# A change to a kernel

A Trainium2 kernel in Tile for eight cores. Each change is traced through the code before it is run; then its result is given, and at the end why.

## The reference

~~~python
import numpy as np
import jax
import jax.numpy as jnp
def _softmax(x, axis=-1):
    return jax.nn.softmax(x, axis=axis)
def _gelu(x):
    return jax.nn.gelu(x, approximate=True)
def _silu(x):
    return jax.nn.silu(x)
def _sigmoid(x):
    return jax.nn.sigmoid(x)
def _layernorm(x, axis=-1, eps=1e-05):
    m = jnp.mean(x, axis=axis, keepdims=True)
    v = jnp.var(x, axis=axis, keepdims=True)
    return (x - m) / jnp.sqrt(v + eps)
def _scatter_add(tgt, idx, src, axis=0):
    return tgt.at[idx].add(src)
def _segment_sum(src, seg, n):
    return jax.ops.segment_sum(src, seg, n)
kernel_name = 'mk_adj_resnorm_d2_adj_r2_eb3365'
def setup_float32(seed: int=0):
    np.random.seed(seed)
    _w = jnp.asarray
    def _rec_inputs():
        import jax
        import jax.numpy as jnp
        _gk = jax.random.key(0)
        x = 1.071e-05 + 0.05001 * jax.random.normal(jax.random.fold_in(_gk, 1), (3072, 128), jnp.float32)
        _a = jax.random.bernoulli(jax.random.fold_in(_gk, 2), 0.00520833, (3072, 3072))
        _a = jnp.logical_or(_a, jnp.eye(3072, dtype=bool))
        _af = _a.astype(jnp.float32)
        _af = _af * jax.random.uniform(jax.random.fold_in(_gk, 3), (3072, 3072), jnp.float32, 0.05, 0.00016276)
        adj = _af
        return (x, adj)
    x, adj = _rec_inputs()
    def _L0_gnn_setup():
        import jax, jax.numpy as jnp
        import numpy as np
        N = 3072
        H = 128
        HEADS = 2
        BLOCKS = 2
        TOPK = 3
        key = jax.random.key(0)
        ks = jax.random.split(key, 10)
        s = 0.05
        hidden = jax.random.normal(ks[0], (N, H), jnp.float32) * s
        A_Global = jax.random.uniform(ks[1], (N, N), jnp.float32) * (1.0 / N)
        w_h = jax.random.normal(ks[2], (3 * H, H), jnp.float32) * s
        w_hf = jax.random.normal(ks[3], (2 * H, H), jnp.float32) * s
        wq = jax.random.normal(ks[4], (BLOCKS, H, H), jnp.float32) * s
        wk = jax.random.normal(ks[5], (BLOCKS, H, H), jnp.float32) * s
        wv = jax.random.normal(ks[6], (BLOCKS, H, H), jnp.float32) * s
        ffn_w = jax.random.normal(ks[7], (BLOCKS, H, H), jnp.float32) * s
        ffn_b = jax.random.normal(ks[8], (BLOCKS, H), jnp.float32) * s
        return {'hidden': hidden, 'A_Global': A_Global, 'w_h': w_h, 'w_hf': w_hf, 'wq': wq, 'wk': wk, 'wv': wv, 'ffn_w': ffn_w, 'ffn_b': ffn_b}
    _L0_gnn_all = _L0_gnn_setup()
    _L0_gnn_in = {k: v for k, v in _L0_gnn_all.items() if k in ('w_h', 'w_hf', 'wq', 'wk', 'wv', 'ffn_w', 'ffn_b')}
    del _L0_gnn_all
    def _L1_gnn_setup():
        import jax, jax.numpy as jnp
        import numpy as np
        N, D_IN, D_HID, D_OUT, K = (5000, 128, 128, 128, 3)
        def cheb_conv(x, L, W, b):
            Tx0 = x
            out = Tx0 @ W[0]
            Tx1 = L @ x
            out = out + Tx1 @ W[1]
            for k in range(2, W.shape[0]):
                Tx2 = 2.0 * (L @ Tx1) - Tx0
                out = out + Tx2 @ W[k]
                Tx0, Tx1 = (Tx1, Tx2)
            return out + b
        key = jax.random.key(0)
        ks = jax.random.split(key, 4)
        x = jax.random.normal(ks[0], (N, D_IN), dtype=jnp.float32)
        L = jax.random.normal(ks[1], (N, N), dtype=jnp.float32) / jnp.sqrt(jnp.float32(N))
        W0 = jax.random.normal(ks[2], (K, D_IN, D_HID), dtype=jnp.float32) / jnp.sqrt(jnp.float32(D_IN))
        b0 = jnp.zeros((D_HID,), dtype=jnp.float32)
        W1 = jax.random.normal(ks[3], (K, D_HID, D_OUT), dtype=jnp.float32) / jnp.sqrt(jnp.float32(D_HID))
        b1 = jnp.zeros((D_OUT,), dtype=jnp.float32)
        return {'x': x, 'L': L, 'W0': W0, 'b0': b0, 'W1': W1, 'b1': b1}
    _L1_gnn_all = _L1_gnn_setup()
    _L1_gnn_in = {k: v for k, v in _L1_gnn_all.items() if k in ('W0', 'b0', 'W1', 'b1')}
    del _L1_gnn_all
    return {'x': x, 'adj': adj, 'L0_gnn_w_h': _L0_gnn_in['w_h'], 'L0_gnn_w_hf': _L0_gnn_in['w_hf'], 'L0_gnn_wq': _L0_gnn_in['wq'], 'L0_gnn_wk': _L0_gnn_in['wk'], 'L0_gnn_wv': _L0_gnn_in['wv'], 'L0_gnn_ffn_w': _L0_gnn_in['ffn_w'], 'L0_gnn_ffn_b': _L0_gnn_in['ffn_b'], 'L1_gnn_W0': _L1_gnn_in['W0'], 'L1_gnn_b0': _L1_gnn_in['b0'], 'L1_gnn_W1': _L1_gnn_in['W1'], 'L1_gnn_b1': _L1_gnn_in['b1']}
def reference_float32(x, adj, L0_gnn_w_h, L0_gnn_w_hf, L0_gnn_wq, L0_gnn_wk, L0_gnn_wv, L0_gnn_ffn_w, L0_gnn_ffn_b, L1_gnn_W0, L1_gnn_b0, L1_gnn_W1, L1_gnn_b1):
    import jax
    import jax.numpy as jnp
    def _L0_gnn_ref(hidden, A_Global, w_h, w_hf, wq, wk, wv, ffn_w, ffn_b):
        import jax, jax.numpy as jnp
        import numpy as np
        N = 3072
        H = 128
        HEADS = 2
        BLOCKS = 2
        TOPK = 3
        dh = H // HEADS
        corr = hidden @ hidden.T
        corr = corr / jnp.linalg.norm(corr, axis=1, keepdims=True)
        A = A_Global + corr
        hw = hidden @ w_h.T
        h0, h1, h2 = jnp.split(hw, 3, axis=-1)
        f = A @ h0 @ w_hf.T
        f0, f1 = jnp.split(f, 2, axis=-1)
        x = h2 + jax.nn.relu(f0 + h1) * f1
        def split_heads(z):
            return z.reshape(N, HEADS, dh).transpose(1, 0, 2)
        for b in range(BLOCKS):
            q = split_heads(x @ wq[b].T)
            k = split_heads(x @ wk[b].T)
            v = split_heads(x @ wv[b].T)
            score = jnp.tanh(jnp.einsum('hnd,hmd->hnm', q, k))
            att = jnp.einsum('hnm,hmd->hnd', score, v)
            att = att.transpose(1, 0, 2).reshape(N, H)
            x = x + jax.nn.relu(att @ ffn_w[b].T + ffn_b[b])
        fenzi = x @ x.T
        fl = jnp.sqrt(jnp.sum(x * x + 1e-06, axis=1, keepdims=True))
        cos_sim = jax.nn.softmax(fenzi / (fl @ fl.T), axis=-1)
        top_v, top_i = jax.lax.top_k(cos_sim, TOPK)
        cw = jax.nn.softmax(top_v, axis=-1)
        neighbor_sess = jnp.sum(cw[..., None] * x[top_i], axis=1)
        return neighbor_sess
    def _L1_gnn_ref(x, L, W0, b0, W1, b1):
        import jax, jax.numpy as jnp
        import numpy as np
        N, D_IN, D_HID, D_OUT, K = (5000, 128, 128, 128, 3)
        def cheb_conv(x, L, W, b):
            Tx0 = x
            out = Tx0 @ W[0]
            Tx1 = L @ x
            out = out + Tx1 @ W[1]
            for k in range(2, W.shape[0]):
                Tx2 = 2.0 * (L @ Tx1) - Tx0
                out = out + Tx2 @ W[k]
                Tx0, Tx1 = (Tx1, Tx2)
            return out + b
        h = jax.nn.elu(cheb_conv(x, L, W0, b0))
        h = jax.nn.elu(cheb_conv(h, L, W1, b1))
        return h
    x = _layernorm(x + _L0_gnn_ref(x, adj, L0_gnn_w_h, L0_gnn_w_hf, L0_gnn_wq, L0_gnn_wk, L0_gnn_wv, L0_gnn_ffn_w, L0_gnn_ffn_b), axis=-1)
    x = _layernorm(x + _L1_gnn_ref(x, adj, L1_gnn_W0, L1_gnn_b0, L1_gnn_W1, L1_gnn_b1), axis=-1)
    return x
_drawn_inputs = setup_float32
def setup_float32(seed=0):
    import zlib
    import numpy as np
    out = dict(_drawn_inputs(seed))
    spreads = {'L1_gnn_b0': (0.0, 0.1), 'L1_gnn_b1': (0.0, 0.1)}
    factors = {}
    for name, (base, spread) in spreads.items():
        noise = np.random.default_rng([zlib.crc32(name.encode()), seed]).standard_normal(out[name].shape)
        drawn = base * np.exp(spread * noise) if base else spread * noise
        out[name] = jnp.asarray(drawn.astype(out[name].dtype))
    for name, factor in factors.items():
        out[name] = (out[name] * factor).astype(out[name].dtype)
    return out
def setup_inputs():
    return {k: jnp.asarray(v).astype(jnp.bfloat16) for k, v in setup_float32(0).items()}
def reference(**inputs):
    out = reference_float32(**{k: v.astype(jnp.float32) for k, v in inputs.items()})
    return jax.tree.map(lambda v: v.astype(jnp.bfloat16), out)
~~~

## The kernel

This version passes the check below. Parts that the changes do not touch are left out, as marked.

~~~python
import concourse.bass as bass
from concourse import mybir
from concourse.masks import make_identity
BF = mybir.dt.bfloat16
F32 = mybir.dt.float32
ACT = mybir.ActivationFunctionType
ALU = mybir.AluOpType
R, T, P = 8, 3, 128
GROUPS = [list(range(8))]
ORDER = [(0, 0), (0, 1), (1, 0), (1, 1), (0, 2), (1, 2), (2, 0), (2, 1), (2, 2)]
ORDERED = {mybir.EngineType.PE, mybir.EngineType.Activation, mybir.EngineType.DVE, mybir.EngineType.Pool}
def input_shard_spec():
    return {"adj": (("core_a", "core_b", "hbm"), None)}
def kernel(tc, ins, outs):
    nc = tc.nc
    out = outs[0]
    with (
        tc.sbuf_pool(name="const", bufs=1) as cp,
        tc.sbuf_pool(name="work", bufs=2) as wp,
        tc.psum_pool(name="psum", bufs=2) as pp,
        tc.tile_pool(name="dram", bufs=1, space=bass.MemoryType.DRAM) as dp,
    ):
        Body(tc, nc, ins, out, cp, wp, pp, dp).run()
class Body:
    def __init__(self, tc, nc, ins, out, cp, wp, pp, dp):
        self.tc, self.nc, self.ins, self.out = tc, nc, ins, out
        self.cp, self.wp, self.pp, self.dp = cp, wp, pp, dp
    def c(self, shape, dt, name):
        return self.cp.tile(shape, dt, name=name, tag=name)
    def w(self, shape, dt, name, bufs=2):
        return self.wp.tile(shape, dt, name=name, tag=name, bufs=bufs)
    def bank(self, k, shape, dt, name):
        self.nps = getattr(self, "nps", 0) + 1
        return self.pp.tile(shape, dt, name=f"{name}_{self.nps}", tag=f"ps{self.nps}", bufs=1, offset=2048 * k)
    def big(self, shape, dt, name):
        self.kb = (getattr(self, "kb", -1) + 1) % len(self.slots)
        return self.bank(2 * self.slots[self.kb], shape, dt, name)
    def rot(self, shape, dt, name):
        self.kr = (getattr(self, "kr", -1) + 1) % len(self.rots)
        return self.bank(self.rots[self.kr], shape, dt, name)
    def att_ps(self, shape, dt, name):
        return self.bank(6, shape, dt, name)
    def misc(self, shape, dt, name="misc"):
        self.kmm = (getattr(self, "kmm", -1) + 1) % len(self.miscs)
        return self.bank(self.miscs[self.kmm], shape, dt, name)
    def m1(self, shape, dt, name):
        if self.late:
            self.km = 13 - getattr(self, "km", 6)
            return self.bank(self.km, shape, dt, name)
        return self.misc(shape, dt, name)
    def warm(self, n, rhs, lhs=None):
        ps = self.att_ps([P, 512], F32, "warm")
        for _ in range(n):
            self.nc.tensor.matmul(ps[:, :rhs.shape[-1]], rhs[:, :P] if lhs is None else lhs, rhs, start=True, stop=True)
    def load(self):
        nc, ins = self.nc, self.ins
# ... lines 57 to 71 left out
        sy.dma_start(out=self.A[1][:], in_=adj[:, 1, :])
        for n in ("wk", "wv", "wq", "ffn_w"):
            self.nat[n] = self.c([P, 2, P], BF, "nat_" + n)
            if n == "ffn_w":
# ... lines 76 to 86 left out
    def consts(self):
# ... lines 88 to 92 left out
        self.wz = self.c([P, P], BF, "wz")
        nc.vector.memset(self.wz[:], 0.5)
        self.mhalf = self.c([P, 1], F32, "mhalf")
        nc.vector.memset(self.mhalf[:], -0.5)
        self.mone = self.c([P, 1], F32, "mone")
        nc.vector.memset(self.mone[:], -1.0)
        self.xe = self.c([P, P + 1], F32, "xe")
        nc.vector.memset(self.xe[:, P:], (1e-6 * P) ** 0.5)
        self.ones = self.c([2, P], BF, "ones")
        nc.vector.memset(self.ones[:], 1.0)
        iot = self.c([P, 24], mybir.dt.int32, "iot")
        nc.gpsimd.iota(iot[:], pattern=[[1, 24]], base=0, channel_multiplier=0)
        self.iota = self.c([P, 24], F32, "iota")
# ... lines 106 to 114 left out
        self.xl = self.c([P, T * P], BF, "xl")
        nc.scalar.copy(
            self.xl[:], self.xall[:].rearrange("p r t f -> p r (t f)")[:, bass.ds(pid, 1), :].rearrange("p o f -> p (o f)")
        )
    def setup(self):
        nc = self.nc
        V, S, PE = nc.vector, nc.scalar, nc.tensor
        G = self.att_ps([P, 512], F32, "G")
        for i in range(24):
            s = self.xall[:, i // 3, i % 3, :]
            PE.matmul(G[:, :P], s, s, start=(i == 0), stop=(i == 23))
        Gf = self.c([P, P], F32, "Gf")
        V.tensor_copy(Gf[:], G[:, :P])
        ps = self.rot([P, 3, P], BF, "xlps")
        for c in range(T):
            PE.transpose(ps[:, c, :], self.xl[:, c * P:(c + 1) * P], self.idb[:])
        xlT = self.c([P, 3, P], BF, "xlT")
        xlTf = self.c([P, 3, P], F32, "xlTf")
        S.copy(xlTf[:], ps[:])
        self.adj_quarter(0, 0)
        self.adj_quarter(0, 1)
        gx = self.rot([P, T * P], F32, "Gx")
        for c in range(T):
            PE.matmul(gx[:, c * P:(c + 1) * P], xlTf[:, c, :], Gf[:], start=True, stop=True)
        cn2 = self.c([P, T], F32, "cn2")
        rcn = self.c([P, T], F32, "rcn")
        for c in range(T):
            junk = self.w([P, P], F32, "junk")
            V.tensor_tensor_reduce(junk[:], gx[:, c * P:(c + 1) * P], self.xl[:, c * P:(c + 1) * P], 1.0, 0.0, ALU.mult, ALU.add, cn2[:, c:c + 1])
        nc.gpsimd.tensor_tensor(rcn[:], cn2[:], self.mhalf[:].to_broadcast([P, T]), ALU.pow)
        S.copy(xlT[:], ps[:])
        self.adj_quarter(0, 2)
        self.adj_quarter(0, 3)
        wps = self.rot([P, 4, P], BF, "wtps")
        for i, src in enumerate((self.whf[:, 0, :], self.whf[:, 1, :], self.wh[:, 1, :], self.wh[:, 2, :])):
            PE.transpose(wps[:, i, :], src, self.idb[:])
        wt = self.c([P, 4, P], BF, "wt")
        V.tensor_copy(wt[:], wps[:])
        self.xlT, self.wt = xlT, wt
        self.gxs = self.c([P, T, P], F32, "gxs")
        for c in range(T):
            S.mul(self.gxs[:, c, :], gx[:, c * P:(c + 1) * P], rcn[:, c:c + 1])
    def attw(self, b):
        nc, V = self.nc, self.nc.vector
        ps = self.rot([P, 3, P], BF, f"wt_{b}")
        for i, n in enumerate(("wk", "wv", "wq")):
            nc.tensor.transpose(ps[:, i, :], self.nat[n][:, b, :], self.idb[:])
        wqd = self.c([P, 2, 2, 64], BF, f"wqd{b}")
        wkd = self.c([P, 2, 2, 64], BF, f"wkd{b}")
        wv = self.c([P, P], BF, f"wv{b}")
        hd = [ps[:, i, :].rearrange("p (h d) -> p h d", h=2) for i in (0, 2)]
        for d in range(2):
            (V.tensor_copy if b else nc.scalar.copy)(wkd[:, :, d, :], hd[0])
        V.tensor_copy(wv[:], ps[:, 1, :])
        for d in range(2):
            V.tensor_copy(wqd[:, :, d, :], hd[1])
        self.wqd.append(wqd)
        self.wkd.append(wkd)
        self.wv.append(wv)
    def ffw(self):
        ps = self.rot([P, 2, P], BF, "ffps")
        for b in range(2):
            self.nc.tensor.transpose(ps[:, b, :], self.nat["ffn_w"][:, b, :], self.idb[:])
        ff = self.c([P, 2, P], F32, "ff")
        self.nc.vector.tensor_copy(ff[:], ps[:])
        self.ffT = [ff[:, b, :] for b in range(2)]
        yield
        ps = self.rot([P, 2], F32, "bbps")
        self.nc.tensor.matmul(ps[:, 0:1], self.bb[:], self.ones[0:1, 0:1], start=True, stop=True)
        self.nc.tensor.matmul(ps[:, 1:2], self.fb[:, 0, :], self.ones[0:1, 0:1], start=True, stop=True)
        self.b0T = self.c([P, 1], F32, "b0T")
        self.nc.vector.tensor_copy(self.b0T[:], ps[:, 0:1])
        self.nfb = self.c([P, 1], F32, "nfb")
        self.nc.vector.tensor_scalar(self.nfb[:], ps[:, 1:2], -1.0, None, ALU.mult)
        yield
        ps = self.rot([P, P], F32, "fbps")
        self.nc.tensor.matmul(ps[:], self.ones[0:1, :], self.fb[:, 1, :], start=True, stop=True)
        self.fbb = self.c([P, P], F32, "fbb")
        self.nfbb = self.c([P, P], F32, "nfbb")
        self.nc.vector.tensor_copy(self.fbb[:], ps[:])
        self.nc.vector.tensor_scalar(self.nfbb[:], ps[:], -1.0, None, ALU.mult)
        yield
        ctr = self.c([P, P], BF, "ctr")
        self.nc.gpsimd.tensor_scalar(ctr[:], self.idb[:], -1.0 / P, None, ALU.add)
        ps = self.rot([P, P], F32, "W2cps")
        self.nc.tensor.matmul(ps[:], ctr[:], self.W2x[0][:], start=True, stop=True)
        self.W2c = self.c([P, P], BF, "W2c")
        self.nc.vector.tensor_copy(self.W2c[:], ps[:])
        yield
    def adj_quarter(self, c, u):
        nc = self.nc
        A = self.A[c][:].rearrange("q (r p t) -> q r t p", r=R, t=T)
        if u == 0:
            self.adjT.append(self.c([P, R, T, P], BF, f"adjT{c}"))
        ps = self.rot([P, 2 * T, P], BF, "adjps")
        for i in range(2):
            for t in range(T):
                nc.tensor.transpose(ps[:, i * T + t, :], A[:, u * 2 + i, t, :], self.idb[:])
        dst = self.adjT[c][:, u * 2:u * 2 + 2, :, :].rearrange("p r t n -> p (r t) n")
        (nc.vector.tensor_copy if u % 2 and (c, u) != (2, 3) else nc.scalar.copy)(dst, ps[:])
    def y_part(self, c, hook=None):
        nc, PE = self.nc, self.nc.tensor
        Y = self.rot([P, P], F32, "Yps")
        for i in range(24):
            if i == 12 and hook:
                hook()
            if c == 0 and i == 12:
                Wps = self.rot([P, 2 * P], F32, "Wps")
                PE.matmul(Wps[:], self.wh[:, 0, :], self.wt[:, 0:2, :].rearrange("p a b -> p (a b)"), start=True, stop=True)
                self.Wf = self.c([P, 2 * P], F32, "Wf")
                nc.vector.tensor_copy(self.Wf[:], Wps[:])
            PE.matmul(Y[:], self.xall[:, i // T, i % T, :], self.adjT[c][:, i // T, i % T, :], start=(i == 0), stop=False)
        PE.matmul(Y[:], self.gxs[:, c, :], self.idf[:], start=False, stop=True)
        Yf = self.w([P, P], F32, "Yf")
        nc.vector.tensor_copy(Yf[:], Y[:])
        self.Yf[c] = Yf
    def f_part(self, c):
        nc, PE, V = self.nc, self.nc.tensor, self.nc.vector
        f0 = self.rot([P, P], F32, "f0")[:]
        f12 = self.rot([P, 2, P], F32, "f12")
        f1, f2 = f12[:, 0, :], f12[:, 1, :]
        PE.matmul(f0, self.wt[:, 2, :], self.xlT[:, c, :], start=True, stop=False)
        PE.matmul(f2, self.wt[:, 3, :], self.xlT[:, c, :], start=True, stop=True)
        PE.matmul(f0, self.Wf[:, :P], self.Yf[c][:], start=False, stop=True)
        r0 = self.w([P, P], F32, "r0")
        V.tensor_scalar(r0[:], f0, 0.0, None, ALU.max)
        PE.matmul(f1, self.Wf[:, P:], self.Yf[c][:], start=True, stop=True)
        t1 = self.w([P, P], F32, "t1")
        V.tensor_tensor(t1[:], r0[:], f1, ALU.mult)
        xh = self.w([P, P], BF, "xTh", bufs=3)
        V.tensor_tensor(xh[:], t1[:], f2, ALU.add)
        xT = self.c([P, P], F32, f"x0_{c}")
        V.tensor_tensor(xT[:], t1[:], f2, ALU.add)
        self.xT[c], self.xh[c] = xT, xh
    def send(self, dst, src, sem, pat):
        self.nsend += 1
        self.cc.remote_dma_broadcast_einops(dst, src, remote_sem=sem, repeat=pat, local_sem=self.s_loc)
        self.sent.append(src)
    def prepare(self, b, c):
        nc, V = self.nc, self.nc.vector
        xh = self.xh[c]
        kk = self.misc([P, 3 * P], F32, "kk")
        for h in range(2):
            nc.tensor.matmul(kk[:, h * P:(h + 1) * P], self.wkd[b][:, h, :, :].rearrange("p a d -> p (a d)"), xh[:], start=True, stop=True)
        nc.tensor.matmul(kk[:, 2 * P:], xh[:], self.wv[b][:], start=True, stop=True)
        kv = self.c([P, 3 * P], BF, f"kv{b}{c}")
        V.tensor_copy(kv[:], kk[:])
        self.send(self.KV[b][c][:], kv[:, :2 * P], self.s_kv[b][c], "R p f -> S p R f")
        self.cc.wait_inc(self.s_kv[b][c], 16, acquire=[self.KV[b][c][:]])
        self.send(self.VV[b][c][:], kv[:, 2 * P:], self.s_vv[b][c], "R p f -> S p R f")
        self.cc.wait_inc(self.s_vv[b][c], 16, acquire=[self.VV[b][c][:]])
        xlo = self.w([P, P], BF, "xTl")
        V.tensor_tensor(xlo[:], self.xT[c][:], xh[:], ALU.subtract)
        yield
        qps = self.misc([P, 2 * P], F32, "qps")
        for h in range(2):
            w = self.wqd[b][:, h, :, :].rearrange("p a d -> p (a d)")
            nc.tensor.matmul(qps[:, h * P:(h + 1) * P], w, xh[:], start=True, stop=False)
            nc.tensor.matmul(qps[:, h * P:(h + 1) * P], w, xlo[:], start=False, stop=True)
        QQ = self.c([P, 2 * P], BF, f"QQ{b}{c}")
        V.tensor_copy(QQ[:], qps[:])
        V.tensor_tensor(QQ[64:, :], qps[64:, :], QQ[64:, :], ALU.subtract)
        self.QQ[b, c] = QQ
        yield
    def epilogue(self, b, c, att):
        nc, V = self.nc, self.nc.vector
        last = (b, c) == (1, T - 1)
        cp = nc.scalar.copy if last else V.tensor_copy
        af = self.w([P, P], F32, "af")
        cp(af[:], att)
        if b == 0:
            xpb = self.w([P, P], F32, "xpb")
            V.tensor_scalar(xpb[:], self.xT[c][:], self.nfb[:], None, ALU.subtract)
        yield 2 if b else 3
        if last:
            self.km = 6
        ps = self.m1([P, P], F32, "aT")[:]
        nc.tensor.transpose(ps, af[:], self.idf[:])
        if last:
            yield 0
            z = self.m1([P, P], F32, "z")
            nc.tensor.matmul(z[:], self.ones[0:1, :], self.fb[:, b, :], start=True, stop=False)
        aT = self.w([P, P], F32, "aTs")
        cp(aT[:], ps)
        yield 2
        if not last:
            z = self.m1([P, P], F32, "z")
        if b == 0:
            nc.tensor.matmul(z[:], self.ffT[b], aT[:], start=True, stop=True)
            xh = self.w([P, P], BF, "xTh", bufs=3)
            V.scalar_tensor_tensor(xh[:], z[:], self.nfb[:], xpb[:], ALU.max, ALU.add)
            xT = self.c([P, P], F32, f"x1_{c}")
            V.scalar_tensor_tensor(xT[:], z[:], self.nfb[:], xpb[:], ALU.max, ALU.add)
            self.xT[c], self.xh[c] = xT, xh
            yield 2
            for _ in self.prepare(1, c):
# ... lines 311 to 315 left out
            if c < T - 1:
                V.tensor_tensor(xn[:], xp[:], self.fbb[:], ALU.add)
            else:
                V.tensor_copy(xn[:], xp[:])
            self.xN[c] = xn
            return
        x = self.xe[:, :P] if last else self.c([P, P], F32, f"x2_{c}")
        zm = self.w([P, P], F32, "zm")
        junk = self.w([P, P], F32, "junk")
# ... lines 325 to 329 left out
        if last:
# ... lines 331 to 336 left out
            nc.scalar.mul(xn[:], x[:], rfl[:])
        else:
            nc.tensor.matmul(z[:], aT[:], self.ffT[b], start=True, stop=True)
            V.tensor_tensor(zm[:], z[:], self.nfbb[:], ALU.max)
            yield 1
            V.tensor_tensor(x[:], zm[:], self.xN[c][:], ALU.add)
# ... lines 343 to 349 left out
        ps = self.m1([P, P], F32, "xnT")
# ... lines 351 to 354 left out
        hi, lo = (x[:] for x in self.XN[c])
        self.send(hi, xs[:, :P], self.s_xn[c][0], "R p f -> S p R f")
        self.cc.wait_inc(self.s_xn[c][0], 16, acquire=[hi])
        yield 1 if last else 0
        V.tensor_tensor(xs[:, P:], ps[:], xs[:, :P], ALU.subtract)
        self.xns[c] = xs
        self.send(lo, xs[:, P:], self.s_xn[c][1], "R p f -> S p R f")
        self.cc.wait_inc(self.s_xn[c][1], 16, acquire=[lo])
        self.xb.append(xb)
        for i in ((), (0, 1), (2,))[c]:
            self.send(self.XD[i * R * P:(i + 1) * R * P, :].rearrange("(r p) f -> r p f", r=R), self.xb[i][:], self.s_xd, "R p f -> S R p f")
        if last:
            self.cc.wait_inc(self.s_xd, 48, acquire=[self.XD[:, :]])
    def advance(self, g):
        d = next(g, None)
        if d is None:
            self.side.remove(g)
        else:
            self.due[g] = self.half + d
    def halfstep(self):
        self.half += 1
        while due := [g for g in self.side if self.due[g] <= self.half]:
            for g in due:
                self.advance(g)
    def score(self, un):
        nc = self.nc
        b, c, t, u = un
        sc = self.big([P, 4, 2, P], F32, "sc")
        for i in range(4):
            for h in range(2):
                nc.tensor.matmul(sc[:, i, h, :], self.KV[b][t][:, u * 4 + i, h * P:(h + 1) * P], self.QQ[b, c][:, h * P:(h + 1) * P], start=True, stop=True)
        S = self.w([P, 4, 2, P], BF, "S", bufs=4)
        nc.scalar.activation(S[:], sc[:], ACT.Tanh)
        return S
    def av(self, un, S):
        nc = self.nc
        b, c, t, u = un
        if (b, c) not in self.att:
            self.att[b, c] = self.bank(5 + (b + c) % 2, [P, P], F32, "att")
            self.seen[b, c] = 0
        att = self.att[b, c]
        for i in range(4):
            for h in range(2):
                k = self.seen[b, c]
                self.seen[b, c] += 1
                nc.tensor.matmul(
                    att[:, h * 64:(h + 1) * 64], S[:, i, h, :],
                    self.VV[b][t][:, u * 4 + i, h * 64:(h + 1) * 64],
                    start=(k == 0), stop=(k == 47), skip_group_check=True,
                )
        if self.seen[b, c] == 48:
            g = self.epilogue(b, c, att[:])
            self.side.append(g)
            self.advance(g)
    def unit(self):
        un = self.units.pop(0)
        self.pend.append((un, self.score(un)))
        self.halfstep()
        if len(self.pend) > 2:
            self.av(*self.pend.pop(0))
        self.halfstep()
    def fill(self, n, data, k=3):
        ps = self.bank(k, [P, 512], F32, "fill")
        for _ in range(n):
            self.nc.tensor.matmul(ps[:], self.idb[:], data[:, :512], start=True, stop=True)
    def attention(self):
        while len(self.units) > 1:
            self.unit()
        un = self.units.pop(0)
        self.pend.append((un, self.score(un)))
    def cos(self):
        nc, V = self.nc, self.nc.vector
        self.slots = [0, 1, 2]
        self.cand = [self.c([P, T, 8], F32, f"cand{c}") for c in range(T)]
        self.ci = [self.c([P, T, 8], mybir.dt.uint32, f"ci{c}") for c in range(T)]
        self.Zt = [self.c([P, T], F32, f"Zt{c}") for c in range(T)]
        self.kb = 1
        exs = [self.c([P, 1024], BF, f"ex{i}") for i in range(2)]
        def mm(i, ps, *parts):
            c, t = ORDER[i]
            lh, ll = self.xns[c][:, :P], self.xns[c][:, P:]
            hi, lo = self.XN[t]
            for part, u in parts:
                w = slice(u * 4, (u + 1) * 4)
                if part == "hi":
                    nc.tensor.matmul(ps[:, u, :], lh, hi[:, w, :], start=True, stop=False)
                    nc.tensor.matmul(ps[:, u, :], ll, hi[:, w, :], start=False, stop=False)
                else:
                    nc.tensor.matmul(ps[:, u, :], lh, lo[:, w, :], start=False, stop=True)
        def vmax(i, ps):
            c, t = ORDER[i]
            V.max(self.cand[c][:, t, :], ps[:].rearrange("p a b -> p (a b)"))
        def soft(i, ps):
            c, t = ORDER[i]
            nm = self.w([P, 1], F32, "nm")
            nc.scalar.mul(nm[:], self.cand[c][:, t, 0:1], -1.0)
            nc.scalar.activation(exs[i % 2][:], ps[:].rearrange("p a b -> p (a b)"), ACT.Exp, bias=nm[:], scale=1.0, accum_out=self.Zt[c][:, t:t + 1])
        def index(i, ps):
            c, t = ORDER[i]
            V.max_index(self.ci[c][:, t, :], self.cand[c][:, t, :], ps[:].rearrange("p a b -> p (a b)"))
        n = len(ORDER)
        ps = [None] * n
        def scan(i):
            ps[i] = self.big([P, 2, 512], F32, "cosps")
            mm(i, ps[i], ("hi", 0), ("hi", 1), ("lo", 0), ("lo", 1))
        def to(g, mark):
            while next(g) != mark:
                pass
        def zipped(gs, mark):
            gs = list(gs)
            while gs:
                for g in list(gs):
                    if next(g) == mark:
                        gs.remove(g)
        top = {c: self.top3(c) for c in range(T)}
        self.halfstep()
        ps[0] = self.big([P, 2, 512], F32, "cosps")
        self.miscs = [7]
        while self.side:
# ... lines 474 to 479 left out
        vmax(0, ps[0])
        ps[1] = self.big([P, 2, 512], F32, "cosps")
        mm(1, ps[1], ("hi", 0), ("hi", 1))
        self.advance(tail)
# ... lines 484 to 491 left out
        index(1, ps[1])
        ps[3] = self.big([P, 2, 512], F32, "cosps")
        mm(3, ps[3], ("hi", 0))
        self.advance(tail)
# ... lines 496 to 506 left out
        vmax(4, ps[4])
        to(g0, "max")
        index(4, ps[4])
        to(g0, "rank")
# ... lines 511 to 514 left out
        for _ in range(2):
            next(g0)
        to(g1, "max")
        to(g0, "A")
        index(5, ps[5])
# ... lines 520 to 544 left out
        index(6, ps[6])
        to(g2, "max")
        to(g0, "S")
        index(7, ps[7])
# ... lines 549 to 562 left out
    def top3(self, c):
        nc, V = self.nc, self.nc.vector
        cand, Zt = self.cand[c], self.Zt[c]
        cf = cand[:].rearrange("p t e -> p (t e)")
        v8 = self.w([P, 8], F32, "v8")
        V.max(v8[:], cf)
        yield "max"
        nv = self.w([P, 1], F32, "nv")
        nc.scalar.mul(nv[:], v8[:, 0:1], -1.0)
# ... lines 572 to 574 left out
        nc.scalar.activation(e3[:], v8[:, 0:3], ACT.Exp, bias=nv[:], scale=1.0)
        pos = self.w([P, 8], mybir.dt.uint32, "pos")
        V.max_index(pos[:], v8[:], cf)
        yield "rank"
        posf = self.w([P, 3], F32, "posf")
        ofs = self.w([P, 3], mybir.dt.uint32, "ofs")
        if c == T - 1:
            yield "pos"
# ... lines 583 to 588 left out
        def pick(k):
            junk = self.w([P, 24], F32, "junk24")
            idxf.append(self.w([P, 1], F32, f"idxf{k}"))
            V.scalar_tensor_tensor(junk[:], self.iota[:], posf[:, k:k + 1], ci, ALU.is_equal, ALU.mult, accum_out=idxf[k][:])
        def gather(k):
            idx = self.w([P, 1], mybir.dt.uint32, f"idx{k}")
            V.tensor_tensor(idx[:], idxf[k][:], ofs[:, k:k + 1], ALU.add)
            g = self.w([P, P], BF, f"nb{k}", bufs=3)
            nc.gpsimd.indirect_dma_start(
                out=g[:], out_offset=None, in_=self.XD[:, :],
                in_offset=bass.IndirectOffsetOnAxis(ap=idx[:], axis=0),
            )
            nb.append(g)
# ... lines 602 to 611 left out
        Z = self.w([P, 1], F32, "Z")
# ... lines 613 to 635 left out
        own = self.bank((6, 7, 6)[c], [P, 3, P], F32, "yps")
        two = self.bank(5, [P, 3, P], F32, "ypsT") if c else own
        y, yT, up = own[:, 0, :], two[:, 1, :], two[:, 2, :]
        xl = self.xl[:, c * P:(c + 1) * P]
# ... lines 640 to 645 left out
        ys = self.w([P, P], BF, "ysT")
        mv, rs = yield from self.stats(self.st[c], y, lambda: nc.scalar.copy(ys[:], yT[:]))
        yield "S"
        nc.tensor.matmul(up[:], ys[:], self.W2c[:], start=True, stop=True)
        yield "D"
        u = self.c([P, P], BF, f"u0{c}")
        nc.scalar.mul(u[:], up[:], rs[:])
        self.send(self.U[0][c][:], u[:], self.s_u[0][c], "R p f -> S p R f")
        self.cc.wait_inc(self.s_u[0][c], 16, acquire=[self.U[0][c][:]])
        yield "E"
        xb = self.w([P, P], BF, "xcb", bufs=3)
        V.tensor_scalar(xb[:], y[:], mv[:, 0:1], rs[:], ALU.subtract, ALU.mult)
        yield
        x1 = self.c([P, P], F32, f"xr_{c}")
        V.tensor_scalar(x1[:], y[:], mv[:, 0:1], rs[:], ALU.subtract, ALU.mult)
        self.x1[c] = x1
        yield "F"
        ps = self.bank((3, 4, 7)[c], [P, P], BF, "xcT")
        nc.tensor.transpose(ps[:], xb[:], self.idb[:])
        xT = self.c([P, P], BF, f"xcT0{c}")
        nc.scalar.copy(xT[:], ps[:])
        self.xcT[0][c] = xT
        yield "G"
    def stats(self, st, y, also):
        nc, V = self.nc, self.nc.vector
        V.bn_stats(st[:, 0:6], y[:])
        also()
        yield
        mv = self.w([P, 2], F32, "mv", bufs=3)
        V.bn_aggr(mv[:], st[:])
        rs = self.w([P, 1], F32, "rs", bufs=3)
        nc.gpsimd.tensor_tensor(rs[:], mv[:, 1:2], self.mhalf[:], ALU.pow)
        yield
        return mv, rs
    def conv_in(self, l, c, xT):
        nc = self.nc
        self.xcT[l][c] = xT
        up = self.bank((6, 7, 6)[c], [P, P], F32, "ups")
        nc.tensor.matmul(up[:], xT[:], self.W2x[l][:], start=True, stop=True)
        u = self.c([P, P], BF, f"u{l}{c}")
        nc.scalar.copy(u[:], up[:])
        self.send(self.U[l][c][:], u[:], self.s_u[l][c], "R p f -> S p R f")
        self.cc.wait_inc(self.s_u[l][c], 16, acquire=[self.U[l][c][:]])
    def accs(self, base):
        return [dict(ps=self.bank(base + c, [P, P], F32, "acc"), n=0) for c in range(T)]
    def mm(self, a, l, r, last):
        self.nc.tensor.matmul(a["ps"][:], l, r, start=(a["n"] == 0), stop=last)
        a["n"] += 1
    def extra(self, a, pairs):
        for l, r in pairs:
            self.mm(a, l, r, False)
    def parts(self, acc, src, transposed, *order):
        for c, t in order:
            for r in range(R):
                a, s = self.adjT[c][:, r, t, :], src[t][:, r, :]
                l, m = (s, a) if transposed else (a, s)
                self.mm(acc[c], l, m, t == T - 1 and r == R - 1)
    def l1(self):
        nc, V = self.nc, self.nc.vector
        W, U, Y = self.W, self.U, self.Y
        x0, x1 = self.xcT
        def fin_y(l, c, acc):
            y = self.c([P, P], BF, f"yy{l}{c}")
            nc.scalar.copy(y[:], acc[c]["ps"][:])
            self.send(Y[l][c][:], y[:], self.s_y[l][c], "R p f -> S p R f")
            self.cc.wait_inc(self.s_y[l][c], 16, acquire=[Y[l][c][:]])
        def elu(c, acc):
            a = acc[c]["ps"][:]
            e = self.w([P, P], F32, "elu", bufs=3)
            nc.scalar.activation(e[:], a, ACT.Exp, bias=self.b0T[:], scale=1.0)
            e2 = self.w([P, P], F32, "elu2", bufs=3)
            V.tensor_scalar(e2[:], e[:], 1.0, -1.0, ALU.min, ALU.add)
            hT = self.c([P, P], BF, f"xcT1{c}")
            V.scalar_tensor_tensor(hT[:], a, self.b0T[:], e2[:], ALU.add, ALU.max)
            return hT
        def out(c, acc):
            a = acc[c]["ps"][:]
            e = self.w([P, P], F32, "elu", bufs=3)
            nc.scalar.activation(e[:], a, ACT.Exp, bias=self.mone[:], scale=1.0)
            yield
            h = self.w([P, P], F32, "hh", bufs=3)
            V.scalar_tensor_tensor(h[:], e[:], 1.0, a, ALU.min, ALU.max)
            yield
            y = self.w([P, P], F32, "yo", bufs=3)
            V.tensor_tensor(y[:], h[:], self.x1[c][:], ALU.add)
            yield
            st = self.st[T + c]
            V.bn_stats(st[:, 0:6], y[:])
            yield
            mv = self.w([P, 2], F32, "mv3", bufs=3)
            V.bn_aggr(mv[:], st[:])
            rs = self.w([P, 1], F32, "rs3", bufs=3)
            if c == T - 1:
                rv = self.w([P, 1], F32, "rv3")
                V.reciprocal(rv[:], mv[:, 1:2])
                nc.scalar.activation(rs[:], rv[:], ACT.Sqrt)
            else:
                nc.gpsimd.tensor_tensor(rs[:], mv[:, 1:2], self.mhalf[:], ALU.pow)
            yield
            yield
            o = self.c([P, P], BF, f"o{c}")
            V.tensor_scalar(o[:], y[:], mv[:, 0:1], rs[:], ALU.subtract, ALU.mult)
            self.send(self.O[:, :, c, :], o[:], self.s_o[c], "R p f -> S p R f")
            self.cc.wait_inc(self.s_o[c], 16, acquire=[self.O[:, :, c, :]])
            yield
        A = self.accs(0)
# ... lines 752 to 779 left out
        B = self.accs(3)
# ... lines 781 to 790 left out
        C = self.accs(0)
# ... lines 792 to 802 left out
        D = self.accs(3)
# ... lines 804 to 810 left out
        self.parts(D, Y[1], False, (1, 0), (1, 1), (1, 2))
        next(g[1])
        self.parts(D, Y[1], False, (2, 0), (2, 1), (2, 2))
        ov = self.out[:, :].rearrange("(r p t) f -> p r t f", r=R, t=T)
        for i in (0, 0, 0, 0, 0, 1, 1, 0, 1, 1, 1, 2, 2, 2, 1):
            next(g[i])
        nc.sync.dma_start(out=ov[:, :6, 0:2, :], in_=self.O[:, :6, 0:2, :])
        for _ in g[2]:
            pass
        nc.sync.dma_start(out=ov[:, :6, 2, :], in_=self.O[:, :6, 2, :])
        nc.scalar.dma_start(out=ov[:, 6:, :, :], in_=self.O[:, 6:, :, :])
    def run(self):
        nc, tc = self.nc, self.tc
        self.xT, self.xh, self.xN, self.QQ, self.xns, self.x1 = {}, {}, {}, {}, {}, {}
        self.fy, self.Yf, self.att, self.side = {}, {}, {}, []
        self.xcT = [{}, {}]
        self.seen = {}
        self.xb = []
        self.late = False
        self.due, self.half = {}, 0
        self.miscs = [7, 6]
        self.slots, self.rots = [0, 1], [0, 1, 2, 3, 4, 5]
        self.units = [(b, c, t, u) for b in range(2) for c, t in ORDER for u in range(2)]
        self.pend = []
        self.KV = [[self.c([P, R, 2 * P], BF, f"KV{b}{t}") for t in range(T)] for b in range(2)]
        self.VV = [[self.c([P, R, P], BF, f"VV{b}{t}") for t in range(T)] for b in range(2)]
        self.XN = [[self.c([P, R, P], BF, f"XN{t}{i}") for i in range(2)] for t in range(T)]
        self.XD = self.dp.tile([T * R * P, P], BF, name="XD")
        self.U = [[self.c([P, R, P], BF, f"U{l}{t}") for t in range(T)] for l in range(2)]
        self.Y = [[self.c([P, R, P], BF, f"Y{l}{t}") for t in range(T)] for l in range(2)]
        self.O = self.c([P, R, T, P], BF, "O")
        bufs = [x[:] for b in (*self.KV, *self.VV) for x in b] + [x[:] for g in self.XN for x in g] + [self.XD[:, :]]
        bufs += [x[:] for g in (*self.U, *self.Y) for x in g] + [self.O[:]]
        self.b1 = self.c([2, P], BF, "b1")
        nc.vector.memset(self.b1[:], 1.0)
        self.load()
        with tc.manual_schedule(engines=ORDERED):
            self.consts()
            with tc.collective(replica_groups=GROUPS, shared_outs=bufs, sems=35) as cc:
                self.cc = cc
                s = iter(cc.sems)
                self.s_kv = [[next(s) for _ in range(T)] for _ in range(2)]
                self.s_vv = [[next(s) for _ in range(T)] for _ in range(2)]
                self.s_xn = [[next(s) for _ in range(2)] for _ in range(T)]
                self.s_xd = next(s)
                self.s_u = [[next(s) for _ in range(T)] for _ in range(2)]
                self.s_y = [[next(s) for _ in range(T)] for _ in range(2)]
                self.s_o = [next(s) for _ in range(T)]
                self.s_loc = next(s)
                self.nsend, self.sent = 0, []
                self.body()
                cc.wait_inc(
                    self.s_loc, self.nsend * nc.gpsimd.remote_dma_broadcast_local_sem_inc,
                    acquire_for_writing=self.sent, block_collective=True,
                )
    def body(self):
        nc = self.nc
        self.adjT, self.wqd, self.wkd, self.wv = [], [], [], []
        self.setup()
        p = [self.prepare(0, c) for c in range(T)]
        self.y_part(0)
        self.adj_quarter(1, 0)
        self.f_part(0)
        self.attw(0)
        self.adj_quarter(1, 1)
        self.adj_quarter(1, 2)
        next(p[0])
        self.adj_quarter(1, 3)
        self.y_part(1, lambda: next(p[0]))
        self.adj_quarter(2, 0)
        self.f_part(1)
        self.adj_quarter(2, 1)
        self.adj_quarter(2, 2)
        next(p[1])
        self.adj_quarter(2, 3)
        self.rots = [4, 5]
        self.unit()
        self.y_part(2, lambda: (self.unit(), next(p[1])))
        self.unit()
        self.rots = [4, 6]
        self.miscs = [7]
        self.f_part(2)
        self.rots = [4]
        self.unit()
        self.unit()
        self.miscs = [4]
        next(p[2])
        self.miscs = [7]
        self.unit()
        self.W02, self.W2x = [], []
        for l in range(2):
            n = self.c([P, P], BF, f"W02{l}")
            nc.gpsimd.tensor_tensor(n[:], self.W[l][:, 0, :], self.W[l][:, 2, :], ALU.subtract)
            self.W02.append(n)
            n = self.c([P, P], BF, f"W2x{l}")
            nc.gpsimd.tensor_scalar(n[:], self.W[l][:, 2, :], 2.0, None, ALU.mult)
            self.W2x.append(n)
        self.attw(1)
        ff = self.ffw()
        for g in (ff, ff, ff, p[2], ff):
            self.unit()
            next(g)
        self.miscs = [4, 7]
        self.attention()
        self.rots = [4, 5]
        self.cos()
        self.l1()
~~~

## The check

Each version is built for the chip and then run in the instruction-level simulator with its race detector on. The run must end, and the outputs must be finite and agree with the reference within bounds. A version can fail by a data race, a semaphore race, a deadlock, NaN or inf, wrong values, a read of memory that it has not written, or a refusal by the build. The simulator fills memory that was never written with NaN and refuses most reads of bytes that still belong to an earlier tile. Tile gives a tile its slot at its first write; tiles of one tag take their slots in the order in which the code first writes them, while other ready work may be reordered; a deadlock over slots is found when the kernel is built.

## Change 1, to the kernel above

~~~diff
--- before.py
+++ after.py
@@ -2,6 +2,7 @@
 from concourse import mybir
 from concourse.masks import make_identity
 BF = mybir.dt.bfloat16
+F16 = mybir.dt.float16
 F32 = mybir.dt.float32
 ACT = mybir.ActivationFunctionType
 ALU = mybir.AluOpType
@@ -159,18 +160,9 @@
         ps = self.rot([P, 3, P], BF, f"wt_{b}")
         for i, n in enumerate(("wk", "wv", "wq")):
             nc.tensor.transpose(ps[:, i, :], self.nat[n][:, b, :], self.idb[:])
-        wqd = self.c([P, 2, 2, 64], BF, f"wqd{b}")
-        wkd = self.c([P, 2, 2, 64], BF, f"wkd{b}")
-        wv = self.c([P, P], BF, f"wv{b}")
-        hd = [ps[:, i, :].rearrange("p (h d) -> p h d", h=2) for i in (0, 2)]
-        for d in range(2):
-            (V.tensor_copy if b else nc.scalar.copy)(wkd[:, :, d, :], hd[0])
-        V.tensor_copy(wv[:], ps[:, 1, :])
-        for d in range(2):
-            V.tensor_copy(wqd[:, :, d, :], hd[1])
-        self.wqd.append(wqd)
-        self.wkd.append(wkd)
-        self.wv.append(wv)
+        kvq = self.c([P, 3, P], BF, f"kvq{b}")
+        (V.tensor_copy if b else nc.scalar.copy)(kvq[:], ps[:])
+        self.kvq.append(kvq)
     def ffw(self):
         ps = self.rot([P, 2, P], BF, "ffps")
         for b in range(2):
@@ -250,31 +242,30 @@
         self.nsend += 1
         self.cc.remote_dma_broadcast_einops(dst, src, remote_sem=sem, repeat=pat, local_sem=self.s_loc)
         self.sent.append(src)
+    def half_of(self, src, name):
+        h = self.c([P, P], F16, name)
+        self.nc.vector.tensor_scalar(h[:], src, 6e4, -6e4, ALU.min, ALU.max)
+        return h
     def prepare(self, b, c):
         nc, V = self.nc, self.nc.vector
         xh = self.xh[c]
-        kk = self.misc([P, 3 * P], F32, "kk")
-        for h in range(2):
-            nc.tensor.matmul(kk[:, h * P:(h + 1) * P], self.wkd[b][:, h, :, :].rearrange("p a d -> p (a d)"), xh[:], start=True, stop=True)
-        nc.tensor.matmul(kk[:, 2 * P:], xh[:], self.wv[b][:], start=True, stop=True)
-        kv = self.c([P, 3 * P], BF, f"kv{b}{c}")
-        V.tensor_copy(kv[:], kk[:])
-        self.send(self.KV[b][c][:], kv[:, :2 * P], self.s_kv[b][c], "R p f -> S p R f")
+        kk = self.misc([P, 2 * P], F32, "kk")
+        nc.tensor.matmul(kk[:, :P], self.kvq[b][:, 0, :], xh[:], start=True, stop=True)
+        nc.tensor.matmul(kk[:, P:], xh[:], self.kvq[b][:, 1, :], start=True, stop=True)
+        k = self.half_of(kk[:, :P], f"k{b}{c}")
+        self.send(self.KV[b][c][:], k[:], self.s_kv[b][c], "R p f -> S p R f")
+        v = self.c([P, P], BF, f"v{b}{c}")
+        V.tensor_copy(v[:], kk[:, P:])
         self.cc.wait_inc(self.s_kv[b][c], 16, acquire=[self.KV[b][c][:]])
-        self.send(self.VV[b][c][:], kv[:, 2 * P:], self.s_vv[b][c], "R p f -> S p R f")
+        self.send(self.VV[b][c][:], v[:], self.s_vv[b][c], "R p f -> S p R f")
         self.cc.wait_inc(self.s_vv[b][c], 16, acquire=[self.VV[b][c][:]])
         xlo = self.w([P, P], BF, "xTl")
         V.tensor_tensor(xlo[:], self.xT[c][:], xh[:], ALU.subtract)
         yield
-        qps = self.misc([P, 2 * P], F32, "qps")
-        for h in range(2):
-            w = self.wqd[b][:, h, :, :].rearrange("p a d -> p (a d)")
-            nc.tensor.matmul(qps[:, h * P:(h + 1) * P], w, xh[:], start=True, stop=False)
-            nc.tensor.matmul(qps[:, h * P:(h + 1) * P], w, xlo[:], start=False, stop=True)
-        QQ = self.c([P, 2 * P], BF, f"QQ{b}{c}")
-        V.tensor_copy(QQ[:], qps[:])
-        V.tensor_tensor(QQ[64:, :], qps[64:, :], QQ[64:, :], ALU.subtract)
-        self.QQ[b, c] = QQ
+        qps = self.misc([P, P], F32, "qps")
+        nc.tensor.matmul(qps[:], self.kvq[b][:, 2, :], xh[:], start=True, stop=False)
+        nc.tensor.matmul(qps[:], self.kvq[b][:, 2, :], xlo[:], start=False, stop=True)
+        self.QQ[b, c] = self.half_of(qps[:], f"QQ{b}{c}")
         yield
     def epilogue(self, b, c, att):
         nc, V = self.nc, self.nc.vector
@@ -379,11 +370,12 @@
     def score(self, un):
         nc = self.nc
         b, c, t, u = un
-        sc = self.big([P, 4, 2, P], F32, "sc")
+        sc = self.big([P, 2, 4, P], F32, "sc")
         for i in range(4):
             for h in range(2):
-                nc.tensor.matmul(sc[:, i, h, :], self.KV[b][t][:, u * 4 + i, h * P:(h + 1) * P], self.QQ[b, c][:, h * P:(h + 1) * P], start=True, stop=True)
-        S = self.w([P, 4, 2, P], BF, "S", bufs=4)
+                d = slice(h * 64, (h + 1) * 64)
+                nc.tensor.matmul(sc[:, h, i, :], self.KV[b][t][d, u * 4 + i, :], self.QQ[b, c][d, :], start=True, stop=True)
+        S = self.w([P, 2, 4, P], BF, "S", bufs=4)
         nc.scalar.activation(S[:], sc[:], ACT.Tanh)
         return S
     def av(self, un, S):
@@ -398,7 +390,7 @@
                 k = self.seen[b, c]
                 self.seen[b, c] += 1
                 nc.tensor.matmul(
-                    att[:, h * 64:(h + 1) * 64], S[:, i, h, :],
+                    att[:, h * 64:(h + 1) * 64], S[:, h, i, :],
                     self.VV[b][t][:, u * 4 + i, h * 64:(h + 1) * 64],
                     start=(k == 0), stop=(k == 47), skip_group_check=True,
                 )
@@ -832,7 +824,7 @@
         self.slots, self.rots = [0, 1], [0, 1, 2, 3, 4, 5]
         self.units = [(b, c, t, u) for b in range(2) for c, t in ORDER for u in range(2)]
         self.pend = []
-        self.KV = [[self.c([P, R, 2 * P], BF, f"KV{b}{t}") for t in range(T)] for b in range(2)]
+        self.KV = [[self.c([P, R, P], F16, f"KV{b}{t}") for t in range(T)] for b in range(2)]
         self.VV = [[self.c([P, R, P], BF, f"VV{b}{t}") for t in range(T)] for b in range(2)]
         self.XN = [[self.c([P, R, P], BF, f"XN{t}{i}") for i in range(2)] for t in range(T)]
         self.XD = self.dp.tile([T * R * P, P], BF, name="XD")
@@ -865,7 +857,7 @@
                 )
     def body(self):
         nc = self.nc
-        self.adjT, self.wqd, self.wkd, self.wv = [], [], [], []
+        self.adjT, self.kvq = [], []
         self.setup()
         p = [self.prepare(0, c) for c in range(T)]
         self.y_part(0)
~~~

### Trace

1. The hunks, in order.
   - Imports: adds `F16 = mybir.dt.float16`.
   - `attw`: `wqd`, `wkd` and `wv` are replaced by one const tile `kvq{b}`, [128, 3, 128] BF, filled by one copy of the whole `ps` (ScalarE for b=0, VectorE for b=1).
   - `half_of`: new helper. It makes an F16 [128, 128] const tile, written by a VectorE min/max.
   - `prepare`: `kk` shrinks from 3P to 2P F32 columns, `kv` splits into `k` (F16) and `v` (BF), `qps` shrinks to P columns, and `QQ` becomes one F16 tile.
   - `score`: `sc` and `S` go from [P, 4, 2, P] to [P, 2, 4, P]; operands are 64-partition slices `d`.
   - `av`: reads `S[:, h, i, :]`.
   - `run`: `KV` becomes [P, R, P] F16. `body`: initial lists are `adjT, kvq`.

2. `attw`: does each weight sit at the index its reader uses? `enumerate(("wk", "wv", "wq"))` puts wk at 0, wv at 1, wq at 2. `prepare` uses `kvq[b][:, 0, :]` for k, `kvq[b][:, 1, :]` for v and `kvq[b][:, 2, :]` for q. The copy reads bf16 from PSUM and writes bf16 to SBUF, 768 bytes per partition in one bank. The Trainium skill's PSUM page allows both engines to read any element-aligned dtype. `attw(0)` comes before the first `next(p[0])`. `attw(1)` comes before block 1's `prepare(1, c)`, which starts only after an epilogue of block 0.
   That epilogue needs 48 products for (0, c). For c=0 the units are (0,0,0), (0,0,1) and (0,0,2), two each, with (0,0,2) at ORDER index 4, so units 8 and 9 of the list. Units called before `attw(1)`: one, one in the hook, one, two, one, giving six. So the list is filled in time.

3. Orientation of k and q. `matmul(kk[:, :P], kvq[b][:, 0, :], xh)` computes lhsT.T @ rhs with lhsT as [in, out], giving [out feature, node]. Heads are halves of the feature axis: head 0 on partitions 0 to 63, head 1 on 64 to 127. The old rearrangement `"p (h d) -> p h d"` split the same axis the same way, then duplicated each head on both partition halves to carry q's high and low parts. The new q is accumulated in PSUM as wq·xh + wq·xlo and rounded once. Both are the intended product.

4. `kk`: two `start=True` matmuls share one bank (1024 bytes). Does the second clear the first's partial sum? Each is a single-matmul group with start and stop, on disjoint columns. Clearing bits leaves data alone and nothing accumulates afterwards. In `qps`, start=True then start=False go to the same columns with nothing between them in that bank. Closed.
   Can VectorE read `kk[:, :P]` while TensorE writes `kk[:, P:]` in the same bank? The second matmul is written before `half_of`, and dependencies within a PSUM tile are kept by bank, so the read is ordered after it.

5. `half_of`: `tensor_scalar(h, src, 6e4, -6e4, min, max)` takes one PSUM fp32 input and gives an SBUF fp16 output, with two fp32 immediates. The result is a clip to ±6e4, below fp16's maximum. It writes all 128 partitions and all 128 columns, so no byte of `k` or `QQ` is left unwritten. Names `k00`..`k12`, `v00`..`v12` and `QQ00`..`QQ12` are distinct tags in the const pool. The printed `v8` tag is in the work pool.

6. Sends. `self.send(self.KV[b][c][:], k[:], ...)`: source [128, 128] F16, destination [128, 8, 128] F16, pattern `"R p f -> S p R f"`; f is 128 on both sides. `VV` gets `v`, BF on both sides. Semaphores stay one per (b, c) and buffer, with 16 waited for as before. The count `nsend` is unchanged at two per `prepare`, so the final `s_loc` product still matches. The `v` copy now stands between the k send and its wait; it needs only `kk`, which TensorE has already been told to write, so no cycle forms. Removed copies carried no explicit wait.

7. `score`, first trip, un=(0,0,0,0): i=0, h=0, `d`=0:64; lhsT `KV[0][0][0:64, 0, :]`, rhs `QQ[0,0][0:64, :]`, K=64, M=N=128. For h=1, both operands start at partition 64, a legal tile position with matching rows. A trip with u=1, i=3 reads rank 7, the last of R=8. Both operands are F16. The product sums 64 features of one head, which equals the old 128-row product of k with q high plus q low.

8. Do two row tiles meet in one bank? The Trainium skill's PSUM page says TensorE writes from different row tiles of one tiling mode into one bank × quadrant collide, and Tile gives only queue order for TensorE pairs. `sc` is [P, 2, 4, P] F32: h stride is 4·128·4 = 2048 bytes, exactly one bank. Slot 0 puts h=0 in bank 0 and h=1 in bank 1; slot 1 uses banks 2 and 3. Every row tile therefore owns its bank within a unit. With the old [4, 2] layout, both would have met; the new layout avoids it. The next user of bank 0 waits for the Tanh read of that whole tile, which itself follows all eight matmuls. Printed rot tiles in banks 0 to 3 before the first unit are each read by a copy or an elementwise op.
   Callers of `fill` (bank 3) are not among the printed lines, so nothing is claimed about them. `warm` uses bank 6.

9. `S` and `av`. Tanh maps `sc[:]` to `S[:]` with equal shapes, so `S[:, h, i, :]` holds head h, rank u·4+i. `av` pairs it with `VV[b][t][:, u*4+i, h*64:(h+1)*64]`. The k counter still runs i outer, h inner, 0 to 47, so the single `start` at k=0 and `stop` at 47 hold. The att matmuls use all 128 rows, one row tile.

10. Accuracy: is one fp16 q enough where there were two bf16 parts? k was rounded to bf16 (8 significant bits) and now has 11; q goes from about 16 bits to 11. The larger of the two old errors was k's, so the score error falls. Magnitude: x is about 0.03, weights 0.05, so q and k are about 0.03·0.05·√128 ≈ 0.017, well within fp16's normal range. Block 1 grows only modestly: scores are about 0.002, so the attention term stays small. Neither overflow nor flushing matters, and the clip never acts.

11. Leftover names: printed lines have no remaining `wqd`, `wkd`, `self.wv` or `2 * P` index into `KV`. The left-out parts of `consts`, `cos`, `epilogue`, `load`, `out` and `top3` cannot be checked for this. SBUF use falls: KV halves, and the weights and QQ shrink.

12. Forecast: a pass. The riskiest new access is the pair of 64-row tiles in `score`, closed by `sc = self.big([P, 2, 4, P], F32, "sc")`, which gives each head its own bank. The remaining doubt is numerical sensitivity of the top-3 choice and unseen lines.

Verdict before the run: it passes the check (chance of passing: 88 in 100).

### Result

The version passed the check.

## Why change 1 passed

A near version gave wrong values:

~~~text
AssertionError: relative error 3.082854e-02 > 2e-2
assert 0.03082853585418935 < 0.02
~~~

From that version to this one:

~~~diff
--- before.py
+++ after.py
@@ -3,4 +3,5 @@
 from concourse.masks import make_identity
 BF = mybir.dt.bfloat16
+F16 = mybir.dt.float16
 F32 = mybir.dt.float32
 ACT = mybir.ActivationFunctionType
@@ -242,4 +243,8 @@
         self.cc.remote_dma_broadcast_einops(dst, src, remote_sem=sem, repeat=pat, local_sem=self.s_loc)
         self.sent.append(src)
+    def half_of(self, src, name):
+        h = self.c([P, P], F16, name)
+        self.nc.vector.tensor_scalar(h[:], src, 6e4, -6e4, ALU.min, ALU.max)
+        return h
     def prepare(self, b, c):
         nc, V = self.nc, self.nc.vector
@@ -248,9 +253,10 @@
         nc.tensor.matmul(kk[:, :P], self.kvq[b][:, 0, :], xh[:], start=True, stop=True)
         nc.tensor.matmul(kk[:, P:], xh[:], self.kvq[b][:, 1, :], start=True, stop=True)
-        kv = self.c([P, 2 * P], BF, f"kv{b}{c}")
-        V.tensor_copy(kv[:], kk[:])
-        self.send(self.KV[b][c][:], kv[:, :P], self.s_kv[b][c], "R p f -> S p R f")
+        k = self.half_of(kk[:, :P], f"k{b}{c}")
+        self.send(self.KV[b][c][:], k[:], self.s_kv[b][c], "R p f -> S p R f")
+        v = self.c([P, P], BF, f"v{b}{c}")
+        V.tensor_copy(v[:], kk[:, P:])
         self.cc.wait_inc(self.s_kv[b][c], 16, acquire=[self.KV[b][c][:]])
-        self.send(self.VV[b][c][:], kv[:, P:], self.s_vv[b][c], "R p f -> S p R f")
+        self.send(self.VV[b][c][:], v[:], self.s_vv[b][c], "R p f -> S p R f")
         self.cc.wait_inc(self.s_vv[b][c], 16, acquire=[self.VV[b][c][:]])
         xlo = self.w([P, P], BF, "xTl")
@@ -260,7 +266,5 @@
         nc.tensor.matmul(qps[:], self.kvq[b][:, 2, :], xh[:], start=True, stop=False)
         nc.tensor.matmul(qps[:], self.kvq[b][:, 2, :], xlo[:], start=False, stop=True)
-        QQ = self.c([P, P], BF, f"QQ{b}{c}")
-        V.tensor_copy(QQ[:], qps[:])
-        self.QQ[b, c] = QQ
+        self.QQ[b, c] = self.half_of(qps[:], f"QQ{b}{c}")
         yield
     def epilogue(self, b, c, att):
@@ -821,5 +825,5 @@
         self.units = [(b, c, t, u) for b in range(2) for c, t in ORDER for u in range(2)]
         self.pend = []
-        self.KV = [[self.c([P, R, P], BF, f"KV{b}{t}") for t in range(T)] for b in range(2)]
+        self.KV = [[self.c([P, R, P], F16, f"KV{b}{t}") for t in range(T)] for b in range(2)]
         self.VV = [[self.c([P, R, P], BF, f"VV{b}{t}") for t in range(T)] for b in range(2)]
         self.XN = [[self.c([P, R, P], BF, f"XN{t}{i}") for i in range(2)] for t in range(T)]
~~~

The change could most easily have broken in the precision of the scores. The earlier kernel kept q as two bf16 parts stacked on the 128 rows, `V.tensor_tensor(QQ[64:, :], qps[64:, :], QQ[64:, :], ALU.subtract)`, against a duplicated bf16 k. The change keeps one 64-row q per head, so its low part is gone. What replaces it is `h = self.c([P, P], F16, name)` in `half_of`, with `KV` declared F16 as well: q and k are each rounded once to 11 significant bits.

The near version has the same single q and k but rounds both to bf16: `QQ = self.c([P, P], BF, f"QQ{b}{c}")` and `kv = self.c([P, 2 * P], BF, f"kv{b}{c}")`. It ended with `relative error 3.082854e-02 > 2e-2`. The two differ in the F16 tiles, the clip and the split of the k and v copies; v stays bf16 in both. The dtype of q and k is therefore what matters. The likely path is that coarser scores shift x enough to change top-3 choices, which swaps whole neighbour rows; the message does not show this. No run isolates the clip, but it acts only beyond ±6e4. The rule is from the code and the message: the bound is 2e-2, and 8-bit q and k exceed it.

On a chip. No chip run of this version is shown, and a pass in the simulator leaves that open.

The trace in hindsight. Step 10 decided it, by comparing 8, 16 and 11 significant bits for k and q, though it did not foresee that bf16 for both would miss the bound.

Step 2 holds: counted from 0, (0, 2) at ORDER index 4 gives units 8 and 9, and the calls before `attw(1)` are one, one in the hook, one, two, one, which is 6. The `av` calls lag the scores by two units, so the first epilogue comes later still. Step 11 is false in naming `out`: that inner function is printed whole, and the lines left out after it belong to `l1`.

Step 10's magnitudes (0.03, 0.017, 0.002) are estimates that no run printed. Steps 8 and 11 leave unseen lines open; the pass settles them for the simulator only. The top-3 doubt of step 12 is settled for these inputs.

To carry over. When a high/low bf16 pair feeding a matmul is merged into one tile, compare the significant bits of both operands before and after, especially where a top-k selection follows downstream.
